# Sharing the layer-norm tiles between two engines and reordering the first weight sums at the start of the rails stage

A Trainium2 kernel in raw Bass, reviewed for correctness before it was run.

## The reference

~~~python
import numpy as np
import jax
import jax.numpy as jnp
def _softmax(x, axis=-1):
    return jax.nn.softmax(x, axis=axis)
def _gelu(x):
    return jax.nn.gelu(x, approximate=True)
def _silu(x):
    return jax.nn.silu(x)
def _sigmoid(x):
    return jax.nn.sigmoid(x)
def _layernorm(x, axis=-1, eps=1e-05):
    m = jnp.mean(x, axis=axis, keepdims=True)
    v = jnp.var(x, axis=axis, keepdims=True)
    return (x - m) / jnp.sqrt(v + eps)
def _scatter_add(tgt, idx, src, axis=0):
    return tgt.at[idx].add(src)
def _segment_sum(src, seg, n):
    return jax.ops.segment_sum(src, seg, n)
kernel_name = 'mk_gnn_ffn_d2_gnn_r16_b27157'
def setup_inputs(seed: int=0):
    np.random.seed(seed)
    _w = jnp.asarray
    def _rec_inputs():
        import jax
        import jax.numpy as jnp
        _gk = jax.random.key(seed)
        x = -0.0003019 + 1 * jax.random.normal(jax.random.fold_in(_gk, 1), (1250, 1024), jnp.float32)
        src = jax.random.randint(jax.random.fold_in(_gk, 2), (20000,), 0, 1250, jnp.int32)
        dst = jax.random.randint(jax.random.fold_in(_gk, 3), (20000,), 0, 1250, jnp.int32)
        _o = jnp.argsort(dst, stable=True)
        src = src[_o]
        dst = dst[_o]
        return (x, src, dst)
    x, src, dst = _rec_inputs()
    def _L0_gnn_setup():
        import jax, jax.numpy as jnp
        import numpy as np
        N, IN_FEAT, OUT_FEAT, HEADS, E = (1250, 1024, 256, 4, 20000)
        NEG_SLOPE = 0.2
        key = jax.random.key(seed)
        k1, k2, k3, k4, k5, k6 = jax.random.split(key, 6)
        h = jax.random.normal(k1, (N, IN_FEAT), dtype=jnp.float32)
        src = jax.random.randint(k2, (E,), 0, N, dtype=jnp.int32)
        dst = jax.random.randint(k3, (E,), 0, N, dtype=jnp.int32)
        W = jax.random.normal(k4, (HEADS, IN_FEAT, OUT_FEAT), dtype=jnp.float32) * (1.0 / np.sqrt(IN_FEAT))
        a_l = jax.random.normal(k5, (HEADS, OUT_FEAT), dtype=jnp.float32) * (1.0 / np.sqrt(OUT_FEAT))
        a_r = jax.random.normal(k6, (HEADS, OUT_FEAT), dtype=jnp.float32) * (1.0 / np.sqrt(OUT_FEAT))
        return {'h': h, 'W': W, 'a_l': a_l, 'a_r': a_r, 'src': src, 'dst': dst}
    _L0_gnn_all = _L0_gnn_setup()
    _L0_gnn_in = {k: v for k, v in _L0_gnn_all.items() if k in ('W', 'a_l', 'a_r')}
    del _L0_gnn_all
    def _L0_ffn_setup():
        import jax, jax.numpy as jnp
        import numpy as np
        N_HEADS = 4
        RAILS = 64
        RAIL_W = 16
        MULT = 4
        N_EMBD = RAILS * RAIL_W
        B, T = (4, 128)
        key = jax.random.key(seed)
        k1, k2, k3, k4 = jax.random.split(key, 4)
        x = jax.random.normal(k1, (B, T, N_EMBD), dtype=jnp.float32)
        rail_maker = jax.random.normal(k2, (N_HEADS, RAILS, RAIL_W, RAIL_W), dtype=jnp.float32) * 0.02
        rail_up_proj = jax.random.normal(k3, (N_HEADS, RAILS, RAIL_W * MULT, RAIL_W), dtype=jnp.float32) * 0.02
        w_cproj = jax.random.normal(k4, (N_EMBD, N_EMBD * MULT * N_HEADS), dtype=jnp.float32) * 0.02
        return {'x': x, 'rail_maker': rail_maker, 'rail_up_proj': rail_up_proj, 'w_cproj': w_cproj}
    _L0_ffn_all = _L0_ffn_setup()
    _L0_ffn_in = {k: v for k, v in _L0_ffn_all.items() if k in ('rail_maker', 'rail_up_proj', 'w_cproj')}
    del _L0_ffn_all
    def _L1_gnn_setup():
        import jax, jax.numpy as jnp
        import numpy as np
        N = 1250
        E = 20000
        D_IN = 1024
        D_OUT = 1024
        key = jax.random.key(seed)
        k1, k2, k3, k4 = jax.random.split(key, 4)
        x = jax.random.normal(k1, (N, D_IN), dtype=jnp.float32)
        edge_index = jax.random.randint(k2, (2, E), 0, N, dtype=jnp.int64)
        W = jax.random.normal(k3, (D_OUT, D_IN), dtype=jnp.float32) * (1.0 / np.sqrt(D_IN))
        b = jax.random.normal(k4, (D_OUT,), dtype=jnp.float32) * 0.01
        return {'x': x, 'edge_index': edge_index, 'W': W, 'b': b}
    _L1_gnn_all = _L1_gnn_setup()
    _L1_gnn_in = {k: v for k, v in _L1_gnn_all.items() if k in ('W', 'b')}
    del _L1_gnn_all
    def _L1_ffn_setup():
        import jax, jax.numpy as jnp
        import numpy as np
        HIDDEN = 1024
        INTER = 256
        N_EXPERTS = 8
        def geglu(x, w1, w2, w3):
            return jax.nn.gelu(x @ w1, approximate=False) * (x @ w2) @ w3
        key = jax.random.key(seed)
        ks = jax.random.split(key, 8)
        s = 0.02
        x = jax.random.normal(ks[0], (2, 128, HIDDEN), dtype=jnp.float32)
        w1s = jax.random.normal(ks[1], (HIDDEN, INTER), dtype=jnp.float32) * s
        w2s = jax.random.normal(ks[2], (HIDDEN, INTER), dtype=jnp.float32) * s
        w3s = jax.random.normal(ks[3], (INTER, HIDDEN), dtype=jnp.float32) * s
        W1 = jax.random.normal(ks[4], (N_EXPERTS, HIDDEN, INTER), dtype=jnp.float32) * s
        W2 = jax.random.normal(ks[5], (N_EXPERTS, HIDDEN, INTER), dtype=jnp.float32) * s
        W3 = jax.random.normal(ks[6], (N_EXPERTS, INTER, HIDDEN), dtype=jnp.float32) * s
        Wg = jax.random.normal(ks[7], (HIDDEN, N_EXPERTS), dtype=jnp.float32) * s
        return {'x': x, 'w1s': w1s, 'w2s': w2s, 'w3s': w3s, 'W1': W1, 'W2': W2, 'W3': W3, 'Wg': Wg}
    _L1_ffn_all = _L1_ffn_setup()
    _L1_ffn_in = {k: v for k, v in _L1_ffn_all.items() if k in ('w1s', 'w2s', 'w3s', 'W1', 'W2', 'W3', 'Wg')}
    del _L1_ffn_all
    return {'x': x, 'src': src, 'dst': dst, 'L0_gnn_W': _L0_gnn_in['W'], 'L0_gnn_a_l': _L0_gnn_in['a_l'], 'L0_gnn_a_r': _L0_gnn_in['a_r'], 'L0_ffn_rail_maker': _L0_ffn_in['rail_maker'], 'L0_ffn_rail_up_proj': _L0_ffn_in['rail_up_proj'], 'L0_ffn_w_cproj': _L0_ffn_in['w_cproj'], 'L1_gnn_W': _L1_gnn_in['W'], 'L1_gnn_b': _L1_gnn_in['b'], 'L1_ffn_w1s': _L1_ffn_in['w1s'], 'L1_ffn_w2s': _L1_ffn_in['w2s'], 'L1_ffn_w3s': _L1_ffn_in['w3s'], 'L1_ffn_W1': _L1_ffn_in['W1'], 'L1_ffn_W2': _L1_ffn_in['W2'], 'L1_ffn_W3': _L1_ffn_in['W3'], 'L1_ffn_Wg': _L1_ffn_in['Wg']}
def reference(x, src, dst, L0_gnn_W, L0_gnn_a_l, L0_gnn_a_r, L0_ffn_rail_maker, L0_ffn_rail_up_proj, L0_ffn_w_cproj, L1_gnn_W, L1_gnn_b, L1_ffn_w1s, L1_ffn_w2s, L1_ffn_w3s, L1_ffn_W1, L1_ffn_W2, L1_ffn_W3, L1_ffn_Wg):
    import jax
    import jax.numpy as jnp
    def _L0_gnn_ref(h, W, a_l, a_r, src, dst):
        import jax, jax.numpy as jnp
        import numpy as np
        N, IN_FEAT, OUT_FEAT, HEADS, E = (1250, 1024, 256, 4, 20000)
        NEG_SLOPE = 0.2
        z = jnp.einsum('ni,hif->nhf', h, W)
        el = jnp.einsum('nhf,hf->nh', z, a_l)
        er = jnp.einsum('nhf,hf->nh', z, a_r)
        e = jax.nn.leaky_relu(el[src] + er[dst], NEG_SLOPE)
        m = jax.ops.segment_max(e, dst, num_segments=N)
        ex = jnp.exp(e - m[dst])
        s = jax.ops.segment_sum(ex, dst, num_segments=N)
        alpha = ex / s[dst]
        out = jax.ops.segment_sum(alpha[:, :, None] * z[src], dst, num_segments=N)
        return out.reshape(N, HEADS * OUT_FEAT)
    def _L0_ffn_ref(x, rail_maker, rail_up_proj, w_cproj):
        import jax, jax.numpy as jnp
        import numpy as np
        N_HEADS = 4
        RAILS = 64
        RAIL_W = 16
        MULT = 4
        N_EMBD = RAILS * RAIL_W
        B, T = (4, 128)
        b, t, _ = x.shape
        xr = x.reshape(b, t, RAILS, RAIL_W)
        y = jnp.einsum('btri,hrij->bthrj', xr, rail_maker)
        z = jnp.einsum('bthrj,hrkj->bthrk', y, rail_up_proj)
        h = jax.nn.gelu(z.reshape(b, t, -1), approximate=False)
        out = h @ w_cproj.T
        return out
    def _L1_gnn_ref(x, edge_index, W, b):
        import jax, jax.numpy as jnp
        import numpy as np
        N = 1250
        E = 20000
        D_IN = 1024
        D_OUT = 1024
        num_nodes = x.shape[0]
        self_idx = jnp.arange(num_nodes, dtype=edge_index.dtype)
        ei = jnp.concatenate([edge_index, jnp.stack([self_idx, self_idx], axis=0)], axis=1)
        row, col = (ei[0], ei[1])
        h = jnp.einsum('nd,od->no', x, W) + b
        deg = jnp.zeros((num_nodes,), dtype=h.dtype).at[row].add(1.0)
        deg_inv_sqrt = deg ** (-0.5)
        norm = deg_inv_sqrt[row] * deg_inv_sqrt[col]
        msg = norm[:, None] * h[col]
        out = jax.ops.segment_sum(msg, row, num_segments=num_nodes)
        return out
    def _L1_ffn_ref(x, w1s, w2s, w3s, W1, W2, W3, Wg):
        import jax, jax.numpy as jnp
        import numpy as np
        HIDDEN = 1024
        INTER = 256
        N_EXPERTS = 8
        def geglu(x, w1, w2, w3):
            return jax.nn.gelu(x @ w1, approximate=False) * (x @ w2) @ w3
        B, T, C = x.shape
        xf = x.reshape(-1, C)
        shared = geglu(xf, w1s, w2s, w3s)
        logits = xf @ Wg
        idx = jnp.argmax(logits, axis=-1)
        final = jnp.zeros_like(xf)
        for e in range(N_EXPERTS):
            y = geglu(xf, W1[e], W2[e], W3[e])
            final = final + jnp.where((idx == e)[:, None], y, 0.0)
        return (shared + final).reshape(B, T, C)
    edge_index = jnp.stack([src, dst])
    x = x + _L0_gnn_ref(_layernorm(x, axis=-1), L0_gnn_W, L0_gnn_a_l, L0_gnn_a_r, src, dst)
    x = x + _L0_ffn_ref(_layernorm(x, axis=-1)[None], L0_ffn_rail_maker, L0_ffn_rail_up_proj, L0_ffn_w_cproj)[0]
    x = x + _L1_gnn_ref(_layernorm(x, axis=-1), edge_index, L1_gnn_W, L1_gnn_b)
    x = x + _L1_ffn_ref(_layernorm(x, axis=-1)[None], L1_ffn_w1s, L1_ffn_w2s, L1_ffn_w3s, L1_ffn_W1, L1_ffn_W2, L1_ffn_W3, L1_ffn_Wg)[0]
    return x
_drawn_inputs = setup_inputs
def setup_inputs(seed=0):
    import zlib
    import numpy as np
    out = dict(_drawn_inputs(seed))
    spreads = {}
    factors = {'L0_ffn_rail_maker': 5.476,
     'L0_ffn_rail_up_proj': 5.202,
     'L0_ffn_w_cproj': 5.906,
     'L1_gnn_b': 4.796}
    for name, (base, spread) in spreads.items():
        noise = np.random.default_rng([zlib.crc32(name.encode()), seed]).standard_normal(out[name].shape)
        drawn = base * np.exp(spread * noise) if base else spread * noise
        out[name] = jnp.asarray(drawn.astype(out[name].dtype))
    for name, factor in factors.items():
        out[name] = (out[name] * factor).astype(out[name].dtype)
    return out
~~~

## The kernel before

This version passed the check below.

Parts that the change does not touch are left out, as marked.

~~~python
from contextlib import ExitStack
import concourse.bass as bass
from concourse import mybir
F32 = mybir.dt.float32
F32R = mybir.dt.float32r
F16 = mybir.dt.float16
I32 = mybir.dt.int32
U16 = mybir.dt.uint16
ALU = mybir.AluOpType
ACT = mybir.ActivationFunctionType
AX = mybir.AxisListType
NODES = 1250
DIM = 1024
EDGES = 20000
HEADS = 4
P = 125
TILES = NODES // P
CHUNKS = EDGES // P
GROUP = 6
GROUPS = (CHUNKS + GROUP - 1) // GROUP
HALF_C = CHUNKS // 2
HEAD_F = DIM // HEADS
KT = DIM // 128
BANK = 512
RAILS = 64
RAIL_W = 16
RAIL_UP = 64
PAIRS = RAILS // 2
EXPERTS = 8
INTER = 256
SLOT = 128
SLOTS = (NODES - EXPERTS) // SLOT + EXPERTS
EXTRAS = SLOTS - EXPERTS
SLOPE = 0.2
EPS = 1e-5
FAR = -1e30
TINY = 2.0 ** -90
EXPONENT = 0x7F800000
INVERT = 0x7F000000
XN_UP = 256.0
W_UP = 13
COMB_UP = 13
HID_UP = 5
H_UP = 14
WIDE = 112
LARGE = 2048
PICKS = 16
GATE_DOWN = 28
PART = KT * INTER
OUT_DOWN = 2.0 ** (GATE_DOWN - 2 * W_UP) / XN_UP
class Core:
# ... lines 52 to 54 left out
    def sb(self, name, shape, dt):
        return self.ctx.enter_context(self.nc.sbuf_tensor(f"{self.stage}_{name}", shape, dt))
    def ps(self, name, shape):
        return self.ctx.enter_context(self.nc.psum_tensor(f"{self.stage}_{name}", shape, F32))
    def sem(self, name):
        semaphore = self.nc.alloc_semaphore(f"{self.stage}_{name}")
# ... lines 61 to 70 left out
SPLIT = (("hi", "hi"), ("hi", "lo"), ("lo", "hi"))
# ... lines 72 to 74 left out
def opening(nc, ident, room, counts, ct, cnt, deg, indeg, X_all, x, w, a_l, a_r, z_d, el, er, src, dst, maker, up, combs, scales, spare, eps):
    OCTETS = RAILS // 8
    LATE = 6
    X = X_all[0:P]
    with ExitStack() as ctx:
# ... lines 80 to 151 left out
        Z_UP = 14
# ... lines 153 to 583 left out
def attention(nc, X, ident, ct, cnt, z_d, el, er, deg, dis, stat_parts, spare, mean_var, std, rstd, rstd_up, eps, ps, rows_d):
    HALF_T = TILES // 2
    HALF = HALF_T * P
    ZW = HEAD_F + 1
    DEEP = 4
    TAKE_LAG = 3
    BANKS = 8
    with ExitStack() as ctx:
# ... lines 592 to 613 left out
        LAST = HEADS - 1
        SWITCH, LOW_SWITCH = 5 * TILES, 3 * TILES
        LATE_MAX = {2 + 9 * t // 2: t for t in range(TILES)}
        LATE_COLS, LATE_LINES = SWITCH - 6, SWITCH - 4
# ... lines 618 to 620 left out
        EARLY = LAST * TILES
        FIRST_COLS = TILES + 6
# ... lines 623 to 637 left out
        def mask(act, m):
            if m >= 2:
                act.wait_ge(maxed, used_masks(m - 2))
            nc.scalar.activation(no_edge[m % 2], cnt[:, m % TILES, :], ACT.Relu, bias=far[:], scale=FAR).then_inc(edgeless, 1)
        def columns_of(dve, lo, hi, done):
            at = (slice(None), slice(None), slice(lo, hi))
            nc.vector.tensor_tensor(top[at], max_el[at], er[at], ALU.add).then_inc(cols_set, 1)
            dve.wait_ge(cols_set, done + 1)
            nc.vector.scalar_tensor_tensor(peak[at], top[at], SLOPE, top[at], ALU.mult, ALU.max).then_inc(cols_set, 1)
            dve.wait_ge(cols_set, done + 2)
            nc.vector.tensor_tensor(col_a[at], er[at], peak[at], ALU.subtract).then_inc(cols_set, 1)
            nc.vector.scalar_tensor_tensor(col_b[at], er[at], SLOPE, peak[at], ALU.mult, ALU.subtract).then_inc(cols_set, 1)
        with nc.Block() as block:
# ... lines 651 to 671 left out
            def _(act):
                def take_rows(n, row, h):
# ... lines 674 to 676 left out
                    cp.then_inc(rows_set, 1)
                nc.scalar.activation(root[:], deg[:], ACT.Sqrt, bias=1.0).then_inc(root_set, 1)
                act.wait_ge(far_set, 1)
                mask(act, 0)
# ... lines 681 to 725 left out
        STEPS = len(body)
        def bank(g, d):
            return (g * HALF_T + d) % BANKS
        with nc.Block() as block:
# ... lines 730 to 754 left out
            def _(dve):
                def argument(m):
# ... lines 757 to 762 left out
                    nc.vector.scalar_tensor_tensor(arg(m), row_a[:, h, half * HALF:(half + 1) * HALF],
                                                   el[:, s, h:h + 1], low(m), ALU.add, ALU.max).then_inc(arg_set, 1)
                def weigh(m):
                    h, half, s = body[m]
# ... lines 767 to 771 left out
                def take(g):
# ... lines 773 to 786 left out
                    for d in range(HALF_T):
                        b = bank(g, d)
                        to = X[:, half * HALF_T + d, h * HEAD_F:(h + 1) * HEAD_F]
                        nc.vector.scalar_tensor_tensor(to, ps_o[:, b, 0:HEAD_F], inv[:, b:b + 1], to,
                                                       ALU.mult, ALU.add).then_inc(taken, 1)
                def pair_stats(g, d):
                    if d == 0:
                        dve.wait_ge(taken, HALF_T * (g + 1))
                    t, i = (g % 2) * HALF_T + d, g // 4
                    nc.vector.bn_stats(stat_parts[:, t, i, :], X[:, t, i * BANK:(i + 1) * BANK]).then_inc(parts_set, 1)
# ... lines 797 to 823 left out
                dve.wait_ge(rstd_set, 1)
                nc.vector.tensor_scalar(rstd_up[:, 0:HALF_T], rstd[:, 0:HALF_T], XN_UP, None, ALU.mult).then_inc(rstd_set, 1)
                dve.wait_ge(rstd_set, 2)
                for t in range(2):
                    nc.vector.tensor_scalar(xn[t], X[:, t, :], mean_var[:, t, 0:1], rstd_up[:, t:t + 1],
                                            ALU.subtract, ALU.mult).then_inc(xn_set, 1)
                dve.wait_ge(xn_set, 2)
            @block.scalar
            def _(act):
                for m in range(STEPS + 1):
                    if m < STEPS:
# ... lines 835 to 839 left out
                        nc.scalar.activation(low(m), row_b[:, h, half * HALF:(half + 1) * HALF], ACT.Identity,
                                             bias=el_low[:, s, h:h + 1]).then_inc(low_set, 1)
                    if m >= 1:
                        k = m - 1
# ... lines 844 to 855 left out
                act.wait_ge(layer_set, 1)
                nc.scalar.activation(std[:, 0:HALF_T], mean_var[:, 0:HALF_T, 1], ACT.Sqrt, bias=eps[:]).then_inc(std_set, 1)
            @block.tensor
            def _(pe):
                pe.wait_ge(ones_set, 1)
                for m, (h, half, s) in enumerate(body):
# ... lines 862 to 868 left out
                    if m == LATE_LINES:
                        pe.wait_ge(cols_set, 12)
                        pe.wait_ge(taken, 4 * HALF_T)
                        nc.tensor.transpose(ps_last[:, 0:P], cols[:, LAST].rearrange("p k t -> p (k t)"), ident[0:P, 0:P]).then_inc(last_turned, 1)
                    if m == SWITCH:
# ... lines 874 to 879 left out
                    for d in range(HALF_T):
                        n = g * HALF_T + d
                        if s == 0 and n >= BANKS:
                            pe.wait_ge(taken, n - BANKS + 1)
                        mm = nc.tensor.matmul(ps_o[:, bank(g, d), 0:ZW], wt(m)[:, d * P:(d + 1) * P],
                                              zh[:, h, s, :], start=(s == 0), stop=(s == TILES - 1))
                    mm.then_inc(used, 1)
def rails(nc, X, mean_var, rstd, rstd_up, ident, combs, scales, cproj, stat_parts, w_land, row, next_scales, w_next, bias, std, eps, rooms, xt_d, ps):
    W = 2 * P
    K4 = HEADS
    OCTETS = RAILS // 8
    HALF_T = TILES // 2
    WN = HALF_T * P
    UNITS = PAIRS // 2
    STAGES = 5
    PIECES = (slice(0, W), slice(W, WN))
    SOURCE_A = ("a11", "a11", "a21", "a11", "a22", "a11", "a12")
    SOURCE_W = ("b11", "b22", "b12", "b11", "b11", "b22", "b21")
    SCALE = (0, 1, 1, 1, 2, 1, 2)
    BLOCK = {"a11": (0, 0), "a12": (1, 0), "a21": (0, 1), "a22": (1, 1)}
    AT = {"b11": (0, 0), "b12": (0, 1), "b21": (1, 0), "b22": (1, 1)}
    HIDDEN = {1: "a12", 4: "a21", 5: "a11", 6: "a22"}
    PARTS = ((0, 0, 2), (2, 4, 5), (0, 2, 4))
    TOP = {"b12": 0, "b11": 1, "b22": 2, "b21": 3}
    END = UNITS - 1
    END_A = ("a21", "a22", "a21", "a22", "a11", "a12", "a11", "a12")
    END_W = ("b12", "b11", "b22", "b21", "b22", "b21", "b12", "b11")
    END_AT = {"b12": (0, 1), "b11": (1, 1), "b22": (0, 0), "b21": (1, 0)}
    END_SCALE = (0, 0, 1, 1, 1, 1, 0, 0)
    A_TURN = (0, 1, 0, 1, 2, 3, 2, 3)
    W_TURN = (0, 1, 2, 3, 2, 3, 4, 5)
    with ExitStack() as ctx:
# ... lines 912 to 922 left out
        b_of = {n: flat[i // 2][:, (i % 2) * 2048:(i % 2 + 1) * 2048].rearrange("p (k d) -> p k d", k=K4)
                for i, n in enumerate(("b11", "b12", "b22", "b21"))}
        lent = acc[:].rearrange("p a t d -> p (a t d)")
        xn = [rooms[1][0:P, k * DIM:(k + 1) * DIM] for k in range(2)] + [lent[0:P, 0:DIM]]
        stage = [{n: lent[:, 2 * DIM + (2 * k + i) * 500:2 * DIM + (2 * k + i + 1) * 500].bitcast(F16)
                  .rearrange("p (o f) -> p o f", o=OCTETS) for i, n in enumerate(("hi", "lo"))} for k in range(STAGES)]
        sums, tops = c.sb("sums", [128, 4], F32), c.sb("tops", [128, 4], F32)
        bound, two = c.sb("bound", [128, 3], F32), c.sb("two", [128, 3], I32)
        w_scale, out_scale = c.sb("w_scale", [128, 3], I32), c.sb("out_scale", [128, 3], F32)
        warm, warm_set = c.sb("warm", [128, 1], F32), c.sem("warm_set")
        inv_step, taken, late_parts = c.sem("inv_step"), c.sem("att_taken"), c.sem("late_parts")
        late_layer, late_std, late_rstd = c.sem("late_layer"), c.sem("late_std"), c.sem("late_rstd")
        xn_set, xt_turned, xt_hi_set, xt_lo_set = [c.sem(n) for n in ("xn_set", "xt_turned", "xt_hi_set", "xt_lo_set")]
        xs_in, w_in = [c.sem(f"xs_in{k}") for k in range(2)], {n: c.sem(f"{n}_in") for n in AT}
        first_in = c.sem("first_in")
        stored = [c.sem(f"xt_stored{k}") for k in range(STAGES)]
        blank, summed, top_set, step, scale_set = [c.sem(n) for n in ("acc_blank", "w_summed", "w_top_set", "scale_step", "scale_set")]
        gelu_set = {n: c.sem(f"{n}_set") for n in BLOCK}
        h_sum, s_set, t_set = c.sem("h_sum"), c.sem("s_set"), c.sem("t_set")
        a_hi_set, a_lo_set, w_hi_set, w_lo_set = [c.sem(n) for n in ("a_hi_set", "a_lo_set", "w_hi_set", "w_lo_set")]
        acc_sum, acc_used, joined = c.sem("acc_sum"), c.sem("acc_used"), c.sem("joined")
        parts_set, layer_set, std_set, new_rstd = c.sem("parts_set"), c.sem("layer_set"), c.sem("std_set"), c.sem("new_rstd")
        early_room = [combs[n][:].rearrange("p o h f -> p (o h f)").bitcast(F32) for n in ("hi", "lo")]
        late_room = [raw[n][:].rearrange("p h f -> p (h f)") for n in ("a21", "a22")]
        next_land = [r[:, k * DIM:(k + 1) * DIM] for r in early_room + late_room for k in range(2)]
# ... lines 948 to 962 left out
        def goal(q, a, b):
# ... lines 964 to 966 left out
            return X[:, half * HALF_T + a:half * HALF_T + b, cols * BANK:(cols + 1) * BANK]
        def quarter_of(half, cols):
            return X[:, half * HALF_T:(half + 1) * HALF_T, cols * BANK:(cols + 1) * BANK]
        def over_units(eng, body):
# ... lines 971 to 976 left out
        with nc.Block() as block:
            @block.sync
            def _(sp):
# ... lines 980 to 1021 left out
                x_load(1, 0, 1)
                sp.dma_start(row[:], bias.partition_broadcast(128)).then_inc(row_in, 16)
                def body(u, left):
                    at = END_AT if left == 1 else AT
# ... lines 1026 to 1049 left out
                    body(u, END - u)
                sp.wait_ge(a_lo_set, 14 * END + 4)
                next_load(4, 6)
                sp.wait_ge(a_lo_set, 14 * END + 6)
                next_load(6, KT)
            @block.gpsimd
            def _(pool):
                def spread_top(name, u):
                    pool.wait_ge(summed, 4 * u + TOP[name] + 1)
                    pool.sem_inc(pool_tick, 1)
                    nc.gpsimd.partition_all_reduce(tops[:, TOP[name]:TOP[name] + 1], sums[:, TOP[name]:TOP[name] + 1], 128,
                                                   bass.bass_isa.ReduceOp.max).then_inc(top_set, 1)
                for name in ("b12", "b11", "b22"):
                    spread_top(name, 0)
                for k in range(STAGES):
                    pool.wait_ge(stored[k], 32 * TILES // STAGES)
                pool.wait_ge(xt_turned, TILES)
                nc.gpsimd.memset(acc[:], 0.0).then_inc(blank, 1)
                def body(u, b, left):
                    spread_top("b21", u)
                    for name in ("b12", "b11", "b22"):
                        spread_top(name, u + 1)
                over_units(pool, body)
                spread_top("b21", END)
                pool.wait_ge(next_blank, 1)
                nc.gpsimd.memset(next_tops[:, KT + 1:KT + 2], TINY).then_inc(next_tops_set, 1)
# ... lines 1076 to 1078 left out
            @block.scalar
            def _(act):
                def x_hi(t):
                    act.wait_ge(xt_turned, t + 1)
                    if t >= STAGES:
                        act.wait_ge(stored[t % STAGES], 32)
                    nc.scalar.copy(by_four(stage[t % STAGES]["hi"]), turned(t)).then_inc(xt_hi_set, 1)
                def w_sum(name, u, spent, free):
                    act.wait_ge(w_in[name], 32 * u + 16 if name == "b22" else 16 * u + 16)
                    if free is not None:
                        act.wait_ge(a_lo_set, free)
                    k = TOP[name]
                    if not isinstance(u, int) or 4 * u + k >= 1:
                        act.wait_ge(summed, 4 * u + k)
                    junk = raw[spent][:].rearrange("p h f -> p (h f)")[:, 0:K4 * BANK].rearrange("p (k d) -> p k d", k=K4)
                    nc.scalar.activation(junk, b_of[name], ACT.Abs, accum_out=sums[:, k:k + 1]).then_inc(summed, 1)
                def gelu(name, j, before, room, junk_of):
                    bank, lo, hi = PARTS[j]
                    act.wait_ge(h_sum, before + j + 1)
                    if j == 0 and room is not None:
                        act.wait_ge(a_lo_set, room)
                    if j == 0 and junk_of is not None:
                        act.wait_ge(summed, junk_of)
                    if hi - lo == 2:
                        source = ps[:, 5 + bank:7 + bank, 0:2 * W].rearrange("p a (h f) -> p a h f", h=2)
                        to = raw[name][:, :, lo * P:hi * P].rearrange("p (a h) f -> p a h f", a=2)
                    else:
                        source = ps[:, 5 + bank, 0:HEADS * P].rearrange("p (h f) -> p h f", h=HEADS)
                        to = raw[name][:, :, lo * P:hi * P]
                    nc.scalar.activation(to, source, ACT.Gelu, scale=scales["gelu"][:, 0:1]).then_inc(gelu_set[name], 1)
                def a_hi(u, q, b, piece):
                    n = 7 * u + q
# ... lines 1111 to 1116 left out
                    nc.scalar.activation(hid[(q + b) % 2]["hi"][:, :, PIECES[piece]], raw[SOURCE_A[q]][:, :, PIECES[piece]], ACT.Copy,
                                         scale=scales["hidden"][:, 0:1]).then_inc(a_hi_set, 1)
                def w_hi(u, q, b):
                    n = 7 * u + q
                    if q in (0, 6):
                        act.wait_ge(w_in[SOURCE_W[q]], 16 * u + 16)
                    elif q == 5:
                        act.wait_ge(w_in["b22"], 32 * u + 32)
                    else:
                        act.wait_ge(t_set, 4 * u + q)
# ... lines 1127 to 1130 left out
                    nc.scalar.activation(w[(q + b) % 2]["hi"], b_of[SOURCE_W[q]], ACT.Copy,
                                         scale=w_scale[:, k:k + 1].bitcast(F32)).then_inc(w_hi_set, 1)
                def end_a_hi(p):
                    n, turn = 7 * END + p, 7 * END + A_TURN[p]
                    for piece in range(2):
# ... lines 1136 to 1138 left out
                        nc.scalar.activation(hid[(p + 1) % 2]["hi"][:, :, PIECES[piece]], raw[END_A[p]][:, :, PIECES[piece]],
                                             ACT.Copy, scale=scales["hidden"][:, 0:1]).then_inc(a_hi_set, 1)
                def end_w_hi(p):
                    n, k = 7 * END + p, END_SCALE[p]
                    act.wait_ge(w_in[END_W[p]], 32 * END + 16 if END_W[p] == "b22" else 16 * END + 16)
                    act.wait_ge(scale_set, 3 * END + k + 1)
                    act.wait_ge(acc_sum, 5 * n + 5)
                    act.sem_inc(act_tick, 1)
                    nc.scalar.activation(w[(p + 1) % 2]["hi"], b_of[END_W[p]], ACT.Copy,
                                         scale=w_scale[:, k:k + 1].bitcast(F32)).then_inc(w_hi_set, 1)
                def next_hi(lo, hi):
                    act.wait_ge(next_scale_set, 1)
                    act.wait_ge(w_lo_set, 7 * END + 6)
                    for k in range(lo, hi):
                        nc.scalar.activation(next_part["hi"][:, k, :], next_land[k], ACT.Copy,
                                             scale=next_scales["w_up"][:, 0:1].bitcast(F32)).then_inc(next_hi_set, 1)
                for t in range(TILES - 1):
                    x_hi(t)
                    if t == 4:
                        act.wait_ge(late_layer, 1)
                        nc.scalar.activation(std[:, HALF_T:TILES], mean_var[:, HALF_T:TILES, 1], ACT.Sqrt, bias=eps[:]).then_inc(late_std, 1)
                        act.wait_ge(warm_set, 1)
                        nc.scalar.activation(warm[:], warm[:], ACT.Gelu)
                    if t == 3:
                        w_sum("b12", 0, "a12", None)
                    if t == 5:
                        w_sum("b11", 0, "a12", None)
                    if t == 7:
                        w_sum("b22", 0, "a12", None)
                w_hi(0, 0, 0)
                gelu("a11", 0, 0, None, None)
                gelu("a11", 1, 0, None, None)
                x_hi(TILES - 1)
                a_hi(0, 0, 0, 0)
                gelu("a11", 2, 0, None, None)
                a_hi(0, 0, 0, 1)
                w_hi(0, 1, 0)
                for j in range(3):
                    gelu("a21", j, 3, None, None)
                def body(u, b, left):
                    for q in range(7):
                        if q < 6:
                            a_hi(u, q + 1, b, 0)
                            a_hi(u, q + 1, b, 1)
                            if isinstance(u, int) and u == 0 and q == 0:
                                for j in range(3):
                                    gelu("a22", j, 6, None, None)
                            else:
                                w_hi(u, q + 1, b)
# ... lines 1188 to 1225 left out
                act.wait_ge(layer_set, 1)
                nc.scalar.activation(std[:, HALF_T:TILES], mean_var[:, HALF_T:TILES, 1], ACT.Sqrt, bias=eps[:]).then_inc(std_set, 1)
            @block.vector
            def _(dve):
# ... lines 1230 to 1232 left out
                def attention_out():
                    sums = ps[0:P, 3:8, :]
                    nc.vector.tensor_scalar(total[:], sums[:, :, HEAD_F], 1e-30, None, ALU.max).then_inc(inv_step, 1)
                    dve.wait_ge(inv_step, 1)
                    nc.vector.reciprocal(inv[:], total[:]).then_inc(inv_step, 1)
                    dve.wait_ge(inv_step, 2)
                    for d in range(HALF_T):
                        to = X[:, HALF_T + d, (HEADS - 1) * HEAD_F:HEADS * HEAD_F]
                        nc.vector.scalar_tensor_tensor(to, sums[:, d, 0:HEAD_F], inv[:, d:d + 1], to, ALU.mult, ALU.add).then_inc(taken, 1)
                def late_stats():
                    dve.wait_ge(taken, HALF_T)
                    for t in range(HALF_T, TILES):
                        nc.vector.bn_stats(stat_parts[:, t, 1, :], X[:, t, BANK:2 * BANK]).then_inc(late_parts, 1)
                def late_layer_of():
                    dve.wait_ge(late_parts, HALF_T)
                    for t in range(HALF_T, TILES):
                        ag = nc.vector.bn_aggr(mean_var[:, t, :], stat_parts[:, t, :, :])
                    ag.then_inc(late_layer, 1)
                def late_rstd_of():
                    dve.wait_ge(late_std, 1)
                    nc.vector.reciprocal(rstd[:, HALF_T:TILES], std[:, HALF_T:TILES]).then_inc(late_rstd, 1)
                    dve.wait_ge(late_rstd, 1)
                    nc.vector.tensor_scalar(rstd_up[:, HALF_T:TILES], rstd[:, HALF_T:TILES], XN_UP, None, ALU.mult).then_inc(late_rstd, 1)
                    dve.wait_ge(late_rstd, 2)
                def normalise(t):
                    if t >= 3:
                        dve.wait_ge(xt_turned, t - 2)
                    nc.vector.tensor_scalar(xn[t % 3], X[:, t, :], mean_var[:, t, 0:1], rstd_up[:, t:t + 1],
                                            ALU.subtract, ALU.mult).then_inc(xn_set, 1)
                def x_lo(t):
                    dve.wait_ge(xt_hi_set, t + 1)
                    nc.vector.tensor_tensor(by_four(stage[t % STAGES]["lo"]), turned(t), by_four(stage[t % STAGES]["hi"]),
                                            ALU.subtract).then_inc(xt_lo_set, 1)
                def scale_of(k, u):
                    dve.wait_ge(top_set, 4 * u + k + 2)
                    if k == 0:
                        nc.vector.tensor_scalar(bound[:, 0:1], tops[:, 1:2], TINY, None, ALU.add).then_inc(step, 1)
                    elif k == 1:
                        nc.vector.scalar_tensor_tensor(bound[:, 1:2], tops[:, 0:1], bound[:, 0:1], tops[:, 2:3], ALU.add,
                                                       ALU.add).then_inc(step, 1)
                    else:
                        nc.vector.tensor_tensor(bound[:, 2:3], bound[:, 1:2], tops[:, 3:4], ALU.add).then_inc(step, 1)
                    dve.wait_ge(step, 6 * u + 2 * k + 1)
                    nc.vector.tensor_scalar(two[:, k:k + 1], bound[:, k:k + 1].bitcast(I32), EXPONENT, None, ALU.bitwise_and)\
                        .then_inc(step, 1)
                    dve.wait_ge(step, 6 * u + 2 * k + 2)
                    nc.vector.tensor_scalar(out_scale[:, k:k + 1], two[:, k:k + 1].bitcast(F32), scales["out"][:, 0:1], None, ALU.mult)
                    nc.vector.tensor_scalar(w_scale[:, k:k + 1], two[:, k:k + 1], -1.0, float(INVERT + (W_UP << 23)), ALU.mult,
                                            ALU.add).then_inc(scale_set, 1)
                def end_scale_of(k):
                    dve.wait_ge(top_set, 4 * END + (2, 4)[k])
                    nc.vector.scalar_tensor_tensor(bound[:, k:k + 1], tops[:, 2 * k:2 * k + 1], TINY, tops[:, 2 * k + 1:2 * k + 2],
                                                   ALU.add, ALU.add).then_inc(step, 1)
# ... lines 1286 to 1311 left out
                def join(to, extra, done):
                    if done:
                        dve.wait_ge(joined, done)
                    nc.vector.tensor_tensor(to, to, extra, ALU.add).then_inc(joined, 1)
                def a_lo(u, q, b, piece):
                    n = 7 * u + q
                    dve.wait_ge(a_hi_set, 2 * n + piece + 1)
# ... lines 1319 to 1339 left out
                def s4(u):
                    dve.wait_ge(gelu_set["a12"], 3 * u + 3)
                    dve.wait_ge(a_lo_set, 14 * u + 10)
                    nc.vector.tensor_tensor(raw["a11"][:], raw["a12"][:], raw["a11"][:], ALU.subtract).then_inc(s_set, 1)
                def t3(u):
                    dve.wait_ge(w_in["b12"], 16 * u + 16)
                    dve.wait_ge(w_in["b22"], 32 * u + 16)
                    dve.wait_ge(summed, 4 * u + 3)
                    nc.vector.tensor_tensor(b_of["b22"], b_of["b22"], b_of["b12"], ALU.subtract).then_inc(t_set, 1)
                def t1(u):
                    dve.wait_ge(t_set, 4 * u + 1)
                    nc.vector.tensor_tensor(b_of["b12"], b_of["b12"], b_of["b11"], ALU.subtract).then_inc(t_set, 1)
                def t2(u):
                    dve.wait_ge(w_lo_set, 7 * u + 1)
                    dve.wait_ge(t_set, 4 * u + 2)
                    nc.vector.tensor_tensor(b_of["b11"], b_of["b22"], b_of["b11"], ALU.add).then_inc(t_set, 1)
                def t4(u):
                    dve.wait_ge(w_in["b21"], 16 * u + 16)
                    dve.wait_ge(w_lo_set, 7 * u + 4)
                    nc.vector.tensor_tensor(b_of["b11"], b_of["b21"], b_of["b11"], ALU.subtract).then_inc(t_set, 1)
                def take(u, q, a, b):
                    n, k = 7 * u + q, SCALE[q]
# ... lines 1362 to 1374 left out
                def next_scale_of():
                    dve.wait_ge(next_tops_set, 2)
                    nc.vector.tensor_reduce(next_peak[:], next_tops[:, 0:KT], AX.X, ALU.max).then_inc(next_step, 1)
                    dve.wait_ge(next_step, 1)
                    nc.vector.scalar_tensor_tensor(limit[:], next_peak[:], float(DIM), next_tops[:, KT:KT + 1], ALU.mult,
                                                   ALU.add).then_inc(next_step, 1)
                    dve.wait_ge(next_step, 2)
                    nc.vector.tensor_tensor(next_peak[:], next_peak[:], next_tops[:, KT + 1:KT + 2], ALU.max)
                    nc.vector.tensor_tensor(limit[:], limit[:], next_tops[:, KT + 1:KT + 2], ALU.max).then_inc(next_step, 1)
                    dve.wait_ge(next_step, 3)
                    nc.vector.tensor_scalar(next_two[:], next_peak[:].bitcast(I32), EXPONENT, None, ALU.bitwise_and)
# ... lines 1386 to 1394 left out
                        dve.wait_ge(next_hi_set, k + 1)
                        nc.vector.scalar_tensor_tensor(next_part["lo"][:, k, :], next_land[k],
                                                       next_scales["w_up"][:, 0:1].bitcast(F32), next_part["hi"][:, k, :],
                                                       ALU.mult, ALU.subtract).then_inc(next_lo_set, 1)
                def parts_of(t, half):
                    nc.vector.bn_stats(stat_parts[:, t, half, :], X[:, t, half * BANK:(half + 1) * BANK]).then_inc(parts_set, 1)
                def layer_of(lo, hi):
                    for t in range(lo, hi):
                        ag = nc.vector.bn_aggr(mean_var[:, t, :], stat_parts[:, t, :, :])
                    ag.then_inc(layer_set, 1)
                nc.vector.memset(next_peaks[:], 0.0).then_inc(next_blank, 1)
                attention_out()
                normalise(2)
                x_lo(0)
                normalise(3)
                x_lo(1)
                late_stats()
                normalise(4)
                x_lo(2)
                late_layer_of()
                x_lo(3)
                late_rstd_of()
                normalise(5)
                normalise(6)
                x_lo(4)
                normalise(7)
                x_lo(5)
                normalise(8)
                x_lo(6)
                normalise(9)
                x_lo(7)
                scale_of(0, 0)
                x_lo(8)
                w_lo(0, 0, 0)
                x_lo(TILES - 1)
                a_lo(0, 0, 0, 0)
                t3(0)
                a_lo(0, 0, 0, 1)
                scale_of(1, 0)
                dve.wait_ge(xn_set, TILES - 2)
                nc.vector.tensor_tensor(quarter_of(0, 1), quarter_of(0, 1), quarter_of(1, 1), ALU.subtract)
                w_lo(0, 1, 0)
                s3(0)
                dve.wait_ge(blank, 1)
                def body(u, b, left):
                    for q in range(7):
                        if q < 6:
                            a_lo(u, q + 1, b, 0)
                            a_lo(u, q + 1, b, 1)
                        elif left > 1:
                            a_lo(u + 1, 0, 1 - b, 0)
                            a_lo(u + 1, 0, 1 - b, 1)
                        else:
# ... lines 1448 to 1529 left out
                for t in range(4):
                    parts_of(t, 1)
                end_take(7, 4, 5)
                dve.wait_ge(next_lo_set, KT)
                dve.wait_ge(new_rstd, 1)
                dve.wait_ge(acc_used, 21 * END + 15)
                parts_of(4, 1)
                dve.wait_ge(parts_set, 2 * TILES)
            @block.tensor
            def _(pe):
                pe.sem_inc(acc_sum, 10)
                def turn(t):
                    if t >= 2:
                        pe.wait_ge(xn_set, t - 1)
                    if t == 1:
                        pe.wait_ge(taken, HALF_T)
                    if 4 <= t <= 5:
                        pe.wait_ge(xt_lo_set, t - 3)
                    if t >= 6:
                        pe.wait_ge(xt_lo_set, t - 1)
                    for k in range(KT):
                        mm = nc.tensor.transpose(ps[:, turn_bank(t) + k // 4, (k % 4) * P:(k % 4 + 1) * P],
                                                 xn[t % 3][:, k * 128:(k + 1) * 128], ident[0:P, 0:P])
                    mm.then_inc(xt_turned, 1)
                def hidden(name, j, before, turns):
                    pair, half = BLOCK[name]
# ... lines 1556 to 1644 left out
def graph_layer(nc, X, mean_var, rstd, ident, w_land, w_part, row, scales, counts, dis, indeg, combs, stat_parts, std, eps,
                own, own_scales, Wg, w1s, w2s, w3s, routed, split_two, split_d, spare):
    RING = 3
    LANDS, HIGHS = 3, 3
    PARTS = 2 * EXPERTS
    OWN_AT = 15
    HALF_T = TILES // 2
    ORDER = list(range(HALF_T, TILES)) + list(range(HALF_T))
    with ExitStack() as ctx:
# ... lines 1654 to 1680 left out
        SHARED = ("w1", "wg", "w2", "w3")
# ... lines 1682 to 1719 left out
        with nc.Block() as block:
# ... lines 1721 to 1753 left out
            def _(pool):
# ... lines 1755 to 1763 left out
                def part_top(i):
                    pool.wait_ge(part_summed, i + 1)
                    nc.gpsimd.partition_all_reduce(part_tops[:, i:i + 1], part_sums[:, i:i + 1], 128,
                                                   bass.bass_isa.ReduceOp.max).then_inc(part_topped, 1)
                part_top(0)
                part_top(1)
# ... lines 1770 to 1775 left out
                for i in range(2, PARTS):
                    if i == OWN_AT:
                        pool.wait_ge(own_peaks_set, 4)
                        nc.gpsimd.partition_all_reduce(own_tops[:], own_peaks[:], 128, bass.bass_isa.ReduceOp.max).then_inc(own_tops_set, 1)
                    part_top(i)
            @block.scalar
            def _(act):
# ... lines 1783 to 1789 left out
                def part_hi(i):
                    act.wait_ge(part_up_set, i + 1)
                    nc.scalar.activation(high[i % HIGHS][:], land[i % LANDS], ACT.Copy,
                                         scale=part_up[:, i:i + 1].bitcast(F32)).then_inc(part_hi_set, 1)
                def part_steps(q):
                    for i in parts_at(q - 1):
# ... lines 1796 to 1802 left out
                def own_hi():
# ... lines 1804 to 1807 left out
                    for i, n in enumerate(SHARED):
                        nc.scalar.activation(own[n]["hi"], shared[n], ACT.Copy, scale=own_up[:, i:i + 1].bitcast(F32)).then_inc(own_hi_set, 1)
                def x_hi(t):
                    act.wait_ge(turned, t + 1)
# ... lines 1812 to 1816 left out
                def count_hi(j):
                    act.wait_ge(own_set, j + 2)
                    if j >= RING:
                        act.wait_ge(summed, 2 * (j - RING) + 2)
                    nc.scalar.copy(cp[j % RING][:], cnt[j % RING][:]).then_inc(c_hi_set, 1)
                def big_high():
# ... lines 1823 to 1828 left out
                act.wait_ge(late_layer, 1)
                nc.scalar.activation(std[:, 0:HALF_T], mean_var[:, 0:HALF_T, 1], ACT.Sqrt, bias=eps[:]).then_inc(late_std, 1)
                for t in range(TILES):
                    if t + 1 < TILES:
# ... lines 1833 to 2108 left out
def experts(nc, X_all, mean_var, rstd, std, eps, stat_parts, ident, own_w1g, own_w2, own_w3, up_room, w3_room, own_scales, split_two, split_d, W3, xn_d, out):
    TE = [P, TILES, EXPERTS]
    FRESH = 3
    UPS, DOWNS = 7, 5
    XN = 4
    XG = 3
    X = X_all[0:P]
    with ExitStack() as ctx:
# ... lines 2117 to 2194 left out
        UNITS = TILES + SLOTS
# ... lines 2196 to 2627 left out
def program(nc, out, x, src, dst, W0, a_l, a_r, maker, up, cproj, W1g, b1g, w1s, w2s, w3s, W1, W2, W3, Wg):
    Core.spent.clear()
    def scratch(name, shape, dt=F32):
        return nc.dram_tensor(name, shape, dt, kind="Internal").ap()
# ... lines 2632 to 2637 left out
    with ExitStack() as ctx:
        keep = Core(nc, ctx, "keep")
        X_all = keep.sb("X", [128, TILES, DIM], F32)
        X = X_all[0:P]
# ... lines 2642 to 2689 left out
def kernel(x, src, dst, L0_gnn_W, L0_gnn_a_l, L0_gnn_a_r, L0_ffn_rail_maker, L0_ffn_rail_up_proj, L0_ffn_w_cproj,
# ... lines 2691 to 2712 left out
    args = {name: nc.dram_tensor(name, a.shape, mybir.dt.from_np(a.dtype), kind="ExternalInput").ap()
            for name, a in laid.items()}
    out = nc.dram_tensor("out", (NODES, DIM), F32, kind="ExternalOutput").ap()
# ... lines 2716 to 2719 left out
~~~

## The change

The opening of `rails` leaves the vector engine with most of the layer-norm work, so tiles 4, 6 and 8 move to the scalar engine. There each one is a single `Identity` activation with scale `rstd_up` and bias `shift = -mean * rstd_up`. The first unit's weight sums now run b11, b12, b22, so the scale for the first product is ready after one reduction and the b22 sum leaves the turning phase. The late statistics and the in-place quarter subtraction of `X` are rescheduled to match.

~~~diff
--- before.py
+++ after.py
@@ -931,8 +931,10 @@
         w_scale, out_scale = c.sb("w_scale", [128, 3], I32), c.sb("out_scale", [128, 3], F32)
         warm, warm_set = c.sb("warm", [128, 1], F32), c.sem("warm_set")
         inv_step, taken, late_parts = c.sem("inv_step"), c.sem("att_taken"), c.sem("late_parts")
         late_layer, late_std, late_rstd = c.sem("late_layer"), c.sem("late_std"), c.sem("late_rstd")
+        NORM_ACT = (4, 6, 8)
+        shift, shift_set, xn_act_set = c.sb("shift", [P, TILES], F32), c.sem("shift_set"), c.sem("xn_act_set")
         xn_set, xt_turned, xt_hi_set, xt_lo_set = [c.sem(n) for n in ("xn_set", "xt_turned", "xt_hi_set", "xt_lo_set")]
         xs_in, w_in = [c.sem(f"xs_in{k}") for k in range(2)], {n: c.sem(f"{n}_in") for n in AT}
         first_in = c.sem("first_in")
         stored = [c.sem(f"xt_stored{k}") for k in range(STAGES)]
@@ -1058,10 +1060,14 @@
                     pool.wait_ge(summed, 4 * u + TOP[name] + 1)
                     pool.sem_inc(pool_tick, 1)
                     nc.gpsimd.partition_all_reduce(tops[:, TOP[name]:TOP[name] + 1], sums[:, TOP[name]:TOP[name] + 1], 128,
                                                    bass.bass_isa.ReduceOp.max).then_inc(top_set, 1)
-                for name in ("b12", "b11", "b22"):
-                    spread_top(name, 0)
+                def first_top(name, n):
+                    pool.wait_ge(summed, n)
+                    nc.gpsimd.partition_all_reduce(tops[:, TOP[name]:TOP[name] + 1], sums[:, TOP[name]:TOP[name] + 1], 128,
+                                                   bass.bass_isa.ReduceOp.max).then_inc(top_set, 1)
+                for n, name in enumerate(("b11", "b12", "b22")):
+                    first_top(name, n + 1)
                 for k in range(STAGES):
                     pool.wait_ge(stored[k], 32 * TILES // STAGES)
                 pool.wait_ge(xt_turned, TILES)
                 nc.gpsimd.memset(acc[:], 0.0).then_inc(blank, 1)
@@ -1087,10 +1093,12 @@
                     act.wait_ge(w_in[name], 32 * u + 16 if name == "b22" else 16 * u + 16)
                     if free is not None:
                         act.wait_ge(a_lo_set, free)
                     k = TOP[name]
-                    if not isinstance(u, int) or 4 * u + k >= 1:
+                    if not isinstance(u, int) or u >= 1 or name == "b21":
                         act.wait_ge(summed, 4 * u + k)
+                    elif name != "b11":
+                        act.wait_ge(summed, 1 if name == "b12" else 2)
                     junk = raw[spent][:].rearrange("p h f -> p (h f)")[:, 0:K4 * BANK].rearrange("p (k d) -> p k d", k=K4)
                     nc.scalar.activation(junk, b_of[name], ACT.Abs, accum_out=sums[:, k:k + 1]).then_inc(summed, 1)
                 def gelu(name, j, before, room, junk_of):
                     bank, lo, hi = PARTS[j]
@@ -1151,28 +1159,36 @@
                     act.wait_ge(w_lo_set, 7 * END + 6)
                     for k in range(lo, hi):
                         nc.scalar.activation(next_part["hi"][:, k, :], next_land[k], ACT.Copy,
                                              scale=next_scales["w_up"][:, 0:1].bitcast(F32)).then_inc(next_hi_set, 1)
+                def normalise(t):
+                    act.wait_ge(xt_turned, t - 2)
+                    act.wait_ge(shift_set, 1 if t < HALF_T else 2)
+                    nc.scalar.activation(xn[t % 3], X[:, t, :], ACT.Identity, bias=shift[:, t:t + 1],
+                                         scale=rstd_up[:, t:t + 1]).then_inc(xn_act_set, 1)
                 for t in range(TILES - 1):
                     x_hi(t)
-                    if t == 4:
+                    if t == 1:
+                        act.wait_ge(taken, HALF_T)
+                    if t == 2:
+                        w_sum("b11", 0, "a12", None)
+                    if t == 3:
                         act.wait_ge(late_layer, 1)
                         nc.scalar.activation(std[:, HALF_T:TILES], mean_var[:, HALF_T:TILES, 1], ACT.Sqrt, bias=eps[:]).then_inc(late_std, 1)
                         act.wait_ge(warm_set, 1)
                         nc.scalar.activation(warm[:], warm[:], ACT.Gelu)
-                    if t == 3:
+                    if t + 3 in NORM_ACT:
+                        normalise(t + 3)
+                    if t == 6:
                         w_sum("b12", 0, "a12", None)
-                    if t == 5:
-                        w_sum("b11", 0, "a12", None)
-                    if t == 7:
-                        w_sum("b22", 0, "a12", None)
                 w_hi(0, 0, 0)
                 gelu("a11", 0, 0, None, None)
                 gelu("a11", 1, 0, None, None)
                 x_hi(TILES - 1)
                 a_hi(0, 0, 0, 0)
                 gelu("a11", 2, 0, None, None)
                 a_hi(0, 0, 0, 1)
+                w_sum("b22", 0, "a12", None)
                 w_hi(0, 1, 0)
                 for j in range(3):
                     gelu("a21", j, 3, None, None)
                 def body(u, b, left):
@@ -1253,8 +1269,11 @@
                     nc.vector.reciprocal(rstd[:, HALF_T:TILES], std[:, HALF_T:TILES]).then_inc(late_rstd, 1)
                     dve.wait_ge(late_rstd, 1)
                     nc.vector.tensor_scalar(rstd_up[:, HALF_T:TILES], rstd[:, HALF_T:TILES], XN_UP, None, ALU.mult).then_inc(late_rstd, 1)
                     dve.wait_ge(late_rstd, 2)
+                def shift_of(lo, hi):
+                    nc.vector.scalar_tensor_tensor(shift[:, lo:hi], mean_var[:, lo:hi, 0], -1.0, rstd_up[:, lo:hi], ALU.mult,
+                                                   ALU.mult).then_inc(shift_set, 1)
                 def normalise(t):
                     if t >= 3:
                         dve.wait_ge(xt_turned, t - 2)
                     nc.vector.tensor_scalar(xn[t % 3], X[:, t, :], mean_var[:, t, 0:1], rstd_up[:, t:t + 1],
@@ -1263,9 +1282,9 @@
                     dve.wait_ge(xt_hi_set, t + 1)
                     nc.vector.tensor_tensor(by_four(stage[t % STAGES]["lo"]), turned(t), by_four(stage[t % STAGES]["hi"]),
                                             ALU.subtract).then_inc(xt_lo_set, 1)
                 def scale_of(k, u):
-                    dve.wait_ge(top_set, 4 * u + k + 2)
+                    dve.wait_ge(top_set, 1 if k == 0 and isinstance(u, int) and u == 0 else 4 * u + k + 2)
                     if k == 0:
                         nc.vector.tensor_scalar(bound[:, 0:1], tops[:, 1:2], TINY, None, ALU.add).then_inc(step, 1)
                     elif k == 1:
                         nc.vector.scalar_tensor_tensor(bound[:, 1:2], tops[:, 0:1], bound[:, 0:1], tops[:, 2:3], ALU.add,
@@ -1403,37 +1422,37 @@
                         ag = nc.vector.bn_aggr(mean_var[:, t, :], stat_parts[:, t, :, :])
                     ag.then_inc(layer_set, 1)
                 nc.vector.memset(next_peaks[:], 0.0).then_inc(next_blank, 1)
                 attention_out()
+                shift_of(0, HALF_T)
                 normalise(2)
                 x_lo(0)
                 normalise(3)
+                late_stats()
                 x_lo(1)
-                late_stats()
-                normalise(4)
+                late_layer_of()
                 x_lo(2)
-                late_layer_of()
-                x_lo(3)
                 late_rstd_of()
                 normalise(5)
-                normalise(6)
+                shift_of(HALF_T, TILES)
+                x_lo(3)
                 x_lo(4)
                 normalise(7)
                 x_lo(5)
-                normalise(8)
                 x_lo(6)
                 normalise(9)
                 x_lo(7)
                 scale_of(0, 0)
                 x_lo(8)
                 w_lo(0, 0, 0)
                 x_lo(TILES - 1)
                 a_lo(0, 0, 0, 0)
+                a_lo(0, 0, 0, 1)
+                dve.wait_ge(xn_set, 5)
+                dve.wait_ge(xn_act_set, len(NORM_ACT))
+                nc.vector.tensor_tensor(quarter_of(0, 1), quarter_of(0, 1), quarter_of(1, 1), ALU.subtract)
                 t3(0)
-                a_lo(0, 0, 0, 1)
                 scale_of(1, 0)
-                dve.wait_ge(xn_set, TILES - 2)
-                nc.vector.tensor_tensor(quarter_of(0, 1), quarter_of(0, 1), quarter_of(1, 1), ALU.subtract)
                 w_lo(0, 1, 0)
                 s3(0)
                 dve.wait_ge(blank, 1)
                 def body(u, b, left):
@@ -1538,10 +1557,12 @@
             @block.tensor
             def _(pe):
                 pe.sem_inc(acc_sum, 10)
                 def turn(t):
-                    if t >= 2:
-                        pe.wait_ge(xn_set, t - 1)
+                    if t in NORM_ACT:
+                        pe.wait_ge(xn_act_set, NORM_ACT.index(t) + 1)
+                    elif t >= 2:
+                        pe.wait_ge(xn_set, t - 1 - sum(a < t for a in NORM_ACT))
                     if t == 1:
                         pe.wait_ge(taken, HALF_T)
                     if 4 <= t <= 5:
                         pe.wait_ge(xt_lo_set, t - 3)
~~~

## The check

The check is the build for the chip, then a run in the instruction-level simulator with its race detector on. The run must end, and the outputs must be finite and agree with the reference within bounds. The ways it can end:

A. it passes
B. a data race: two accesses to the same memory (SBUF, PSUM or DRAM) that nothing orders, a PSUM bank conflict among them
C. a semaphore race: a wait that different increments can meet, or an increment or clear that is not ordered with a wait and can change what the wait sees
D. deadlock or hang: instructions wait on each other for ever, whether the build finds the cycle, the simulator stops, or the run times out
E. NaN or inf turns up in an output or on the way
F. wrong values: finite, but they differ from the reference by more than the check allows
G. a read of memory that was never written or still holds another tile's data, or an access out of bounds
H. the build refuses the kernel: no space, an operand or instruction that the hardware rules do not allow, or a check of the builder such as low-precision accumulation
I. the chip stops the program with an error

## The review, before the run

**Buffers `xn[0..2]`, now with two writers.** Slot 0 holds tiles 0, 3, 6, 9; slot 1 holds 1, 4, 7; slot 2 holds 2, 5, 8.
- Scalar `normalise(t)` waits `xt_turned >= t - 2`, which is 2, 4 and 6 for tiles 4, 6 and 8. Turns 1, 3 and 5, the previous users of those slots, are then finished.
- Vector tiles 7 and 9 wait for 5 and 7. Turns 4 and 6 have then read the scalar engine's data, after waiting on `xn_act_set`. Both hand-overs are ordered through PE.

**Counts.** Vector `xn_set` runs 2→1, 3→2, 5→3, 7→4, 9→5.
- `t - 1 - sum(a < t for a in NORM_ACT)` gives 1, 2, 3, 4, 5 for turns 2, 3, 5, 7, 9.
- `xn_act_set` reaches 1, 2, 3 for tiles 4, 6, 8, and `NORM_ACT.index(t) + 1` agrees.
- Each semaphore is raised only by compute instructions of one engine, so no wait is ambiguous.

**Operands of the scalar normalise.**
- `shift_of(0, HALF_T)` uses means and `rstd_up` from the previous stage.
- The second `shift_of` follows `dve.wait_ge(late_rstd, 2)`, and tiles 6 and 8 wait `shift_set >= 2`, which covers `rstd_up` as well.
- The last-head columns of tiles 6 and 8 are covered by `act.wait_ge(taken, HALF_T)`.
- Concurrent writes to `shift[:, 5:10]` and `rstd_up[:, 5:10]` are byte-disjoint from column 4. The old code already relied on that with adjacent columns of `tops`.

**Overwriting `X`.** The subtraction into `quarter_of(0, 1)` waits for `xn_set` 5 and `xn_act_set` 3, so every normalise has read `X`. It now runs earlier than before, further ahead of the first `take`.

**Deadlock trace.**
- Scalar t=1 needs `shift_set` 1, which comes straight after `attention_out`.
- Scalar t=3 needs `late_layer`, which vector issues before `x_lo(2)`. It then needs `shift_set` 2, which vector reaches after `late_std`, and scalar has already issued that.
- Turn 4 needs `xn_act_set` 1 and `x_lo(0)`. Turn 6 needs `xn_act_set` 2 and `x_lo(4)`. Turn 8 needs `xn_act_set` 3 and `x_lo(6)`. None of these closes a cycle.
- `a_lo(0, 0, 0, 1)` needs the second `a_hi`, which precedes the moved b22 sum. `t3(0)` needs `summed` 3, and `w_hi(0, 1, 0)` follows that sum on the scalar queue.
- Pool's clear of `acc` now comes after the later b22 reduction. The visible wait on `blank` is vector's, just before the loop, and nothing visible ahead of the b22 sum needs it.

**Weight sums.** `summed` becomes 1, 2, 3 for b11, b12, b22.
- `first_top` waits on exactly these values. The scalar engine's own waits of 1 and 2 protect the shared `raw["a12"]` junk area.
- `scale_of(0, 0)` reads only `tops[:, 1:2]` and waits for `top_set` 1, which is b11. `scale_of(1, 0)` waits for 3.
- b21 and later units keep 4u+k, because the total for unit 0 is still three before b21.
- `first_top` drops the `pool_tick` increment. `part_top` in `graph_layer` uses the same static wait and reduction without one, and no visible line waits on `pool_tick`.

**PSUM.** The order of turns, `x_hi` and `x_lo` is unchanged, and so are PE's `xt_lo_set` waits, so bank reuse is as before.

**`acc` lending.** Slot 2 lies in `acc`. Pool's clear waits `xt_turned` 10, which follows turn 8's read.

**Numerics.** One fused multiply-add with a rounded bias changes only last bits. Operand shapes are `[125, 1]` scale and bias on `[125, 1024]`, which the activation accepts. The ScalarE page of the Trainium skill gives scale and bias as per-partition operands applied before the function.

**Least trusted place.** `w_sum("b11", 0, "a12", None)` moves from t=5 to t=2. The sync engine's load order is not shown. If b11's load sat behind the store of tile 3, this would hang, since `x_hi(3)` now comes after the sum. Loading the first weights ahead of the stores is the natural order and makes it safe. Lesser doubts are 40 more bytes per partition and two more semaphores.

Chances: A 0.79, B 0.06, C 0.02, D 0.06, E 0.01, F 0.02, G 0.01, H 0.03, I 0.00.

Forecast: A

## The result

The version passed the check. It also gave the right result on a Trainium2 chip.

## An earlier try

An earlier version of this change deadlocked:

~~~text
DeadlockException: Deadlock detected!
simulate(): machine quiescent with 14 timeline(s) still parked — deadlock:
  core 0 I-18484: parked on DeviceAcquire { device: Engine { engine: Activation, component: WAIT_STAGE }, role: OTHER, parts: DeviceParts { mask: 65535, mode: 0 } }
  core 0 I-5965: parked on SemWait { wait: SyncWait { sync_type: semaphore, id: 112, ant_name: Some("rails_xt_lo_set"), wait_mode: sem_ge_imm, wait_value: Some(4), wait_reg: None }, receive_overhead_ns: 0 }
  core 0 I-6465: parked on SemWait { wait: SyncWait { sync_type: semaphore, id: 126, ant_name: Some("rails_w_summed"), wait_mode: sem_ge_imm, wait_value: Some(2), wait_reg: None }, receive_overhead_ns: 35 }
  core 0 I-6467: parked on DeviceAcquire { device: Engine { engine: Pool, component: WAIT_STAGE }, role: OTHER, parts: DeviceParts { mask: 65535, mode: 0 } }
  core 0 I-6471: parked on DeviceAcquire { device: Engine { engine: Pool, component: WAIT_STAGE }, role: OTHER, parts: DeviceParts { mask: 65535, mode: 0 } }
[cut]
~~~

From that version to this one:

~~~diff
--- before.py
+++ after.py
@@ -1163,27 +1163,27 @@
                 def normalise(t):
                     act.wait_ge(xt_turned, t - 2)
                     act.wait_ge(shift_set, 1 if t < HALF_T else 2)
                     nc.scalar.activation(xn[t % 3], X[:, t, :], ACT.Identity, bias=shift[:, t:t + 1],
                                          scale=rstd_up[:, t:t + 1]).then_inc(xn_act_set, 1)
                 for t in range(TILES - 1):
                     x_hi(t)
                     if t == 1:
                         act.wait_ge(taken, HALF_T)
-                    if t + 3 in NORM_ACT:
-                        normalise(t + 3)
                     if t == 2:
                         w_sum("b11", 0, "a12", None)
                     if t == 3:
                         act.wait_ge(late_layer, 1)
                         nc.scalar.activation(std[:, HALF_T:TILES], mean_var[:, HALF_T:TILES, 1], ACT.Sqrt, bias=eps[:]).then_inc(late_std, 1)
                         act.wait_ge(warm_set, 1)
                         nc.scalar.activation(warm[:], warm[:], ACT.Gelu)
+                    if t + 3 in NORM_ACT:
+                        normalise(t + 3)
                     if t == 6:
                         w_sum("b12", 0, "a12", None)
                 w_hi(0, 0, 0)
                 gelu("a11", 0, 0, None, None)
                 gelu("a11", 1, 0, None, None)
                 x_hi(TILES - 1)
                 a_hi(0, 0, 0, 0)
                 gelu("a11", 2, 0, None, None)
                 a_hi(0, 0, 0, 1)
~~~

## Which parts matter

Each of these was run through the same check:

- the change without its part at lines 1422 to 1543 (from `normalise(8)`) of the kernel before: failed with a data race ("RaceCondition: Single-core race (core 0) / WRITE(rails_acc) without proper synchronization with prior op WRITE(rails_acc) which is Activation instruction #415, but this WRITE is only synchronized with Activation instructions through #414. / Prior Instruction I-6609 : ACT Activation wait:S[rails_shift_set]>=2 out=[dt.float32@rails_acc_set:[[7680, 125], [1, 1024]]] in=[dt.float32@keep_X_set+8192:[[10240, 125], [1, 1024]], dt.float32@rails_shift_set+8:[[10, 125], [1, 1]], dt.float32@keep_rstd_up_set+8:[[10, 125], [1, 1]], 0] func=ActivationFunctionType.Iden")

## Why

**The scalar trip that prepares tile 6.** This is where the earlier try deadlocked, and the diff shows the one move of two lines that cured it. With `t + 3 in NORM_ACT`, trip 3 calls `normalise(6)`, which waits `shift_set >= 2`.

- In the earlier try that call stood before the `Sqrt` of the same trip.
- The second `shift_set` increment comes from the vector engine's `shift_of(HALF_T, TILES)`. That stands after `late_rstd_of()`, whose first line is `dve.wait_ge(late_std, 1)`.
- In the printed lines of `rails`, only that `Sqrt` posts `late_std`.

So the scalar engine waited for vector, and vector waited for an instruction queued behind the scalar wait. The parked list fits. `x_lo(3)` follows `late_rstd_of()`, so `xt_lo_set` stays at 3 under a wait for 4. The b12 sum is in trip 6, so `summed` stays at 1 under a wait for 2. Now the `Sqrt` is issued first and the cycle is open.

**Slots of `xn` with two writers.** `act.wait_ge(xt_turned, t - 2)` gives 2, 4 and 6 for tiles 4, 6 and 8, after the turns that read the slots last. PE waits on `xn_act_set` 1, 2, 3 for these tiles and on `xn_set` 1 to 5 for tiles 2, 3, 5, 7, 9.

The run without lines 1422 to 1543 raced. The prior write it prints reads `keep_X_set+8192`, which is 8 × 1024, and `shift` column 8, so it is the scalar `normalise(8)`. In that run vector's `normalise(8)` was back. Both engines wait for `xt_turned` 6 and write the same slot in `acc`, and no printed wait orders the two writes, so the second write is most likely vector's. The printed text does not name the second instruction. The run also dropped PE's new waits and the reordered tail, so it does not test those singly.

By count, that version had a second fault. Vector would post `xn_set` six times, while `turn(8)` would wait for 7. The race was reported first.

**The in-place subtraction on `X`.** It waits `xn_set` 5 and `xn_act_set` 3. The old `TILES - 2`, which is 8, could never be met with five increments (not run). By the code the two waits also look implied. `x_lo(TILES - 1)` precedes them and follows turn 9, and PE had waited for both counts by then. Dropping them was not run.

**The weight sums.** `summed` now counts b11, b12, b22.

- The old rule `summed >= 4 * u + k` would make b11, with k = 1, wait for 1 before any sum exists, and the scalar queue would stop (not run). The new branch gives b11 no wait on `summed`, b12 a wait for 1 and b22 a wait for 2.
- `scale_of(0, 0)` reads `tops[:, 1:2]` at `top_set` 1, which is right only because `first_top` reduces b11 first.
- The b22 sum stands before `w_hi(0, 1, 0)`. That call waits `t_set` 1 from `t3(0)`, which waits `summed` 3. One line lower, the sum would have closed a cycle (not run).

**Numerics.** Folding the mean into `shift` replaces subtract-then-multiply by a scale and a bias. The Trainium skill's ScalarE page describes that as one fused multiply-add with a single rounding. The printed code adds one rounded intermediate, `shift`, in place of the rounded difference, and the check passed.

**Not settled.** The weight load order is left out above. The pass shows that the early b11 sum does not hang, not by how much its data is early. Dropping `pool.sem_inc(pool_tick, 1)` from the first reductions did no harm in the passing run; why it was there is not shown.

## On a chip

The version also gave the right result on a Trainium2 chip. What a simulator pass alone might leave open is the activation table: `Identity` for tiles 6 and 8 now runs after the early `Gelu` warm-up, as some of the `Abs` sums already did, and the Trainium skill's ScalarE page says a function absent from the active set gives wrong values without a fault, while cheap ones such as identity and abs are in every set. The page adds that a pass of the compiler back end normally places the needed load. All of that rests on the page, and nothing shown measures it separately for this kernel.

## The review in hindsight

The forecast of A was right. The step that decided it was the trace of scalar trip 3: "It then needs `shift_set` 2, which vector reaches after `late_std`, and scalar has already issued that." The earlier try differs from this version in that order alone and deadlocked there. The count of `xn_set` and `xn_act_set` per turn was the other deciding step, and the race in the run without the later part shows what an uncoordinated tile 8 does.

One weighting could be better. The review named the early b11 sum as its least trusted place because of the hidden load order. The visible order of `Sqrt` and `normalise(6)` inside one trip was the tighter spot, since swapping two adjacent blocks breaks it. The review checked that order but gave it one sentence among the deadlock items.

## What to carry to other kernels

When work moves from one in-order engine to another, list each new wait on the receiving engine together with every increment that the awaited engine needs first. None of those increments may sit later in the receiving engine's own queue; here two adjacent blocks in one loop trip made the difference between a deadlock and a pass. Remove the moved work from its old engine and split the reader's wait counts in the same edit, because a half-moved tile gave two unordered writes to one slot.
